# A change to a kernel

A Trainium2 kernel in Tile for eight cores. Each change is traced through the code before it is run; then its result is given, and at the end why.

## The inputs

From the reference program:

~~~python
kernel_name = 'mk_recurrent_d1_jaxref_r8_4da4af'
~~~

The reference program's inputs, by name, type and shape, before any split over the cores:

~~~text
L0_attn_x: bfloat16 [8, 512, 128]
L0_attn_Wkqv: bfloat16 [4, 128, 384]
L0_attn_Wm1: bfloat16 [4, 128, 256]
L0_attn_bm1: bfloat16 [4, 256]
L0_attn_Wm2: bfloat16 [4, 128, 128]
L0_attn_bm2: bfloat16 [4, 128]
L0_attn_gn_g: bfloat16 [4, 128]
L0_attn_gn_b: bfloat16 [4, 128]
L0_attn_Wf1: bfloat16 [4, 128, 256]
L0_attn_bf1: bfloat16 [4, 256]
L0_attn_Wf2: bfloat16 [4, 256, 128]
L0_attn_bf2: bfloat16 [4, 128]
L0_attn_ln_g: bfloat16 [4, 128]
L0_attn_ln_b: bfloat16 [4, 128]
L0_ffn_gate_w: bfloat16 [128, 8]
L0_ffn_w1: bfloat16 [8, 128, 512]
L0_ffn_b1: bfloat16 [8, 512]
L0_ffn_w2: bfloat16 [8, 512, 128]
L0_ffn_b2: bfloat16 [8, 128]
~~~

## The kernel

This version passes the check below.

~~~python
import numpy as np
import ml_dtypes
import concourse.bass as bass
import concourse.tile as tile
from concourse import mybir
from contextlib import ExitStack
BF = mybir.dt.bfloat16
FH = mybir.dt.float16
F32 = mybir.dt.float32
AF = mybir.ActivationFunctionType
OP = mybir.AluOpType
AX = mybir.AxisListType
L, S, D, NT, E = 4, 512, 128, 4, 8
ZS = 1.0 / 256.0
PS = 1.0 / 256.0
def input_shard_spec():
    return {"L0_attn_x": (("core_a", "core_b", "hbm"), None, None)}
def kernel(tc: tile.TileContext, ins: dict, outs: list) -> None:
    nc = tc.nc
    out = outs[0]
    V, A, P, T = nc.vector, nc.scalar, nc.gpsimd, nc.tensor
    eye = np.eye(128, dtype=np.float32)
    one = np.ones((128, 128), np.float32)
    tok = np.arange(512, dtype=np.float32).reshape(4, 128).T
    rn_np = (1.0 + np.sqrt(tok)) * np.sqrt(128.0) * ZS
    desc_np = np.tile(np.arange(8, 0, -1, dtype=np.float32)[None, :], (128, 4))
    cf_np = np.concatenate([rn_np, np.full((128, 4), -0.5), np.full((128, 4), 1e-5), desc_np], 1).astype(np.float32)
    blob = np.concatenate(
        [
            eye.astype(ml_dtypes.bfloat16).view(np.uint16),
            eye.astype(np.float16).view(np.uint16),
            (np.triu(one) * ZS).astype(np.float16).view(np.uint16),
            np.ascontiguousarray(cf_np).view(np.uint16),
        ],
        1,
    )
    c_d = nc.inline_tensor(np.ascontiguousarray(blob).view(np.float32), name="c_d")
    EPSM = float(1e-5 * PS * PS)
    with ExitStack() as es:
        cp = es.enter_context(tc.sbuf_pool(name="const", bufs=1))
        wk = es.enter_context(tc.sbuf_pool(name="work", bufs=2))
        sm = es.enter_context(tc.sbuf_pool(name="small", bufs=4))
        dr = es.enter_context(tc.tile_pool(name="dr", bufs=1, space=bass.MemoryType.DRAM))
        ps = es.enter_context(tc.psum_pool(name="ps", bufs=4))
        pz = es.enter_context(tc.psum_pool(name="pz", bufs=1))
        pm = es.enter_context(tc.psum_pool(name="pm", bufs=3))
        def pst(shape, dt=F32, name="c"):
            return ps.tile(shape, dt, tag="c", name=name)
        def pmt(shape, dt=F32, name="m"):
            return pm.tile(shape, dt, tag="m", name=name)
        misc = pz.tile([128, 256], F32, name="misc")
        X = cp.tile([128, 4, 128], BF, name="X")
        x_d = ins["L0_attn_x"][0]
        nc.sync.dma_start(out=X[:], in_=x_d.rearrange("(t p) d -> p t d", p=128))
        cst = cp.tile([128, blob.shape[1] // 2], F32, name="cst")
        nc.sync.dma_start(out=cst[:], in_=c_d[:])
        wkqv = [cp.tile([128, n, 384], BF, name=f"wkqv{n}") for n in (1, L - 1)]
        wm1 = [cp.tile([128, n, 256], BF, name=f"wm1{n}") for n in (1, L - 1)]
        wkqv_d = ins["L0_attn_Wkqv"].rearrange("l d f -> d l f")
        wm1_d = ins["L0_attn_Wm1"].rearrange("l d f -> d l f")
        nc.sync.dma_start(out=wkqv[0][:], in_=wkqv_d[:, 0:1, :])
        nc.sync.dma_start(out=wm1[0][:], in_=wm1_d[:, 0:1, :])
        R = cp.tile([128, 128], BF, name="R")
        rows, NR = {}, 40
        names = ["L0_attn_gn_g", "L0_attn_gn_b", "L0_attn_bf2", "L0_attn_ln_g", "L0_attn_ln_b", "L0_attn_bm2"]
        def param_rows(nms, eng):
            for nm in nms:
                r = 8 + 4 * names.index(nm)
                eng.dma_start(out=R[r : r + 4, :], in_=ins[nm][:, :])
                rows[nm] = r
        param_rows(names[3:], nc.sync)
        nc.sync.dma_start(out=R[32:40, :], in_=ins["L0_attn_bf1"].rearrange("l (h d) -> (l h) d", d=128))
        gw = cp.tile([128, 8], BF, name="gw")
        nc.sync.dma_start(out=gw[:], in_=ins["L0_ffn_gate_w"][:, :])
        XP = cp.tile([128, 4, 128], BF, name="XP")
        nc.sync.dma_start(out=XP[:], in_=x_d.rearrange("(p k) d -> p k d", k=4))
        wm2 = cp.tile([128, L, 128], BF, name="wm2")
        nc.sync.dma_start(out=wm2[:], in_=ins["L0_attn_Wm2"].rearrange("l d f -> d l f"))
        wf1 = cp.tile([128, L, 256], BF, name="wf1")
        nc.sync.dma_start(out=wf1[:], in_=ins["L0_attn_Wf1"].rearrange("l d f -> d l f"))
        wf2 = cp.tile([128, L, 2, 128], BF, name="wf2")
        nc.sync.dma_start(out=wf2[:], in_=ins["L0_attn_Wf2"].rearrange("l (h p) d -> p l h d", p=128))
        lgB = cp.tile([128, L, 128], BF, name="lgB")
        nc.sync.dma_start(out=lgB[:], in_=ins["L0_attn_ln_g"][:, :].partition_broadcast(128))
        lbB = cp.tile([128, L, 128], BF, name="lbB")
        nc.sync.dma_start(out=lbB[:], in_=ins["L0_attn_ln_b"][:, :].partition_broadcast(128))
        nc.sync.dma_start(out=wkqv[1][:], in_=wkqv_d[:, 1:L, :])
        nc.sync.dma_start(out=wm1[1][:], in_=wm1_d[:, 1:L, :])
        w1 = cp.tile([128, E, 128, 4], BF, name="w1")
        nc.sync.dma_start(out=w1[:].rearrange("p e f c -> p e (f c)"), in_=ins["L0_ffn_w1"].rearrange("e d f -> d e f"))
        w2 = cp.tile([128, E, 4, 128], BF, name="w2")
        nc.sync.dma_start(out=w2[:].rearrange("p e c d -> p e (c d)"), in_=ins["L0_ffn_w2"].rearrange("e (p c) d -> p e (c d)", p=128))
        b1r = cp.tile([8, 128, 4], BF, name="b1r")
        b2r = cp.tile([8, 128], BF, name="b2r")
        nc.sync.dma_start(out=b1r[:].rearrange("e f c -> e (f c)"), in_=ins["L0_ffn_b1"][:, :])
        nc.sync.dma_start(out=b2r[:], in_=ins["L0_ffn_b2"][:, :])
        identb = cst[:, 0:64].bitcast(BF)
        ident, upper = cst[:, 64:128].bitcast(FH), cst[:, 128:192].bitcast(FH)
        cf = cst[:, 192:236]
        rn, nhalf, epst = cf[:, 0:4], cf[:, 4:8], cf[:, 8:12]
        desc = cf[:, 12:44].rearrange("p (t e) -> p t e", e=8)
        onesb = cp.tile([128, 128], BF, name="onesb")
        invN = cp.tile([128, 128], BF, name="invN")
        inv128 = cp.tile([128, 128], BF, name="inv128")
        cent = cp.tile([128, 128], FH, name="cent")
        ones1_t = cp.tile([1, 256], FH, name="ones1")
        epsc_t = cp.tile([1, 1], FH, name="epsc")
        ones1, epsc = ones1_t[:], epsc_t[:]
        first = len(nc.cur_bb.bb.instructions)
        es.enter_context(nc.allow_low_precision(reason="rounded for the ones matmul either way"))
        wide = cp.tile([128, 256], BF, name="wide")
        V.memset(wide[:], 0.0)
        V.memset(epsc, float(np.sqrt(128 * 1e-5)))
        warm = cp.tile([1, 1], FH, name="warm")
        A.activation(out=warm[:], in_=epsc, func=AF.Gelu)
        V.memset(ones1, 1.0)
        V.memset(onesb[:], 1.0)
        V.memset(invN[:], 1.0 / 65536.0)
        V.memset(inv128[:], 1.0 / 128.0)
        P.dma_start(out=R[0:8, :], in_=ins["L0_attn_bm1"].rearrange("l (h d) -> (l h) d", d=128))
        param_rows(names[:3], P)
        def rsqrt(dst, src, n):
            P.tensor_tensor(out=dst, in0=src, in1=nhalf[:, 0:n], op=OP.pow)
        jobs, clock, banks = [], [0], [0, 0]
        class Job:
            def __init__(self, stages, deps=(), rel=None):
                self.stages, self.deps, self.rel = stages, list(deps), rel
                self.at, self.last, self.eng = 0, -1, None
                jobs.append(self)
            def step(self, budget):
                eng, cost, fn = self.stages[self.at][:3]
                need = self.stages[self.at][3:]
                if budget is None:
                    for d in need:
                        while d.at < len(d.stages):
                            d.step(None)
                else:
                    if any(d.at < len(d.stages) or d.last == clock[0] for d in need):
                        return False
                    if budget.get(eng, 0) < 0.5 * cost:
                        return False
                    if self.at and self.eng != eng and self.last == clock[0]:
                        return False
                    if not self.at:
                        if any(d.at < len(d.stages) or d.last == clock[0] for d in self.deps):
                            return False
                        if self.rel is not None and banks[0] >= 3:
                            return False
                    budget[eng] -= cost
                if not self.at and self.rel is not None:
                    banks[0] += 1
                fn()
                if self.at == self.rel:
                    if budget is None:
                        banks[0] -= 1
                    else:
                        banks[1] += 1
                self.last, self.eng = clock[0], eng
                self.at += 1
                return True
        def fill(keep=True, **budget):
            clock[0] += 1
            banks[:] = [banks[0] - banks[1], 0]
            for jb in list(jobs):
                while jb.at < len(jb.stages) and jb.step(budget):
                    pass
                if jb.at == len(jb.stages):
                    jobs.remove(jb)
            if keep:
                pulse(int(budget.get("T", 0) / 0.107))
        def force(jb):
            while jb.at < len(jb.stages):
                while not jb.at and jb.rel is not None and banks[0] - banks[1] >= 3:
                    o = next(o for o in jobs if o.rel is not None and 0 < o.at <= o.rel)
                    o.step(None)
                jb.step(None)
        def flush():
            while jobs:
                fill(T=9, V=9, A=9, P=9, keep=False)
        def pulse(n):
            for _ in range(n):
                T.matmul(misc[:, 0:256], lhsT=wide[:, 0:128], rhs=wide[:], start=True, stop=True)
        PT = cp.tile([128, 40], F32, name="PT")
        bmA = cp.tile([128, L], F32, name="bmA")
        bmG = cp.tile([128, L], F32, name="bmG")
        bmS = cp.tile([128, L], F32, name="bmS")
        ngn = cp.tile([128, L], F32, name="ngn")
        gbm = cp.tile([128, L], F32, name="gbm")
        def params():
            pt_ps = pmt([128, 64], BF, "pt_ps")
            T.transpose(pt_ps[:, 0:NR], R[0:NR, :], identb[0:NR, 0:NR])
            V.tensor_copy(out=PT[:, 0:NR], in_=pt_ps[:, 0:NR])
        def params2():
            V.tensor_scalar(out=bmG[:], in0=PT[:, 1:8:2], scalar1=0.5, scalar2=None, op0=OP.mult)
            V.tensor_scalar(out=bmA[:], in0=PT[:, 0:8:2], scalar1=PS, scalar2=None, op0=OP.mult)
        def params3():
            g = PT[:, rows["L0_attn_gn_g"] : rows["L0_attn_gn_g"] + 4]
            V.tensor_scalar(out=bmS[:], in0=PT[:, rows["L0_attn_bm2"] : rows["L0_attn_bm2"] + 4], scalar1=PS, scalar2=None, op0=OP.mult)
            V.tensor_scalar(out=ngn[:], in0=g, scalar1=-1.0, scalar2=None, op0=OP.mult)
            V.tensor_tensor(out=gbm[:], in0=g, in1=bmS[:], op=OP.mult)
        def par(nm, i):
            return PT[:, rows[nm] + i : rows[nm] + i + 1]
        AT, W1f, W2h, Wbar, Wf2c, bfr, gbb, b2c = ([None] * L for _ in range(8))
        tmp = {}
        def prep_a(l):
            def t(i):
                def f():
                    if i == 0:
                        tmp["tpw", l] = pmt([128, 3, 128], BF, "tpw")
                    T.transpose(tmp["tpw", l][:, i, :], wkqv[l > 0][:, max(l - 1, 0), i * 128 : (i + 1) * 128], identb)
                return f
            def ev():
                tmp["wT", l] = wk.tile([128, 3, 128], BF, name="wT")
                A.activation(out=tmp["wT", l][:], in_=tmp["tpw", l][:], func=AF.Copy)
            def f1():
                tmp["fold", l] = pmt([128, 384], F32, "fold")
                wT = tmp["wT", l]
                T.matmul(tmp["fold", l][:, 0:128], lhsT=wT[:, 1, :], rhs=wT[:, 0, :], start=True, stop=True)
            def f2():
                T.matmul(tmp["fold", l][:, 128:384], lhsT=tmp["wT", l][:, 2, :], rhs=wm1[l > 0][:, max(l - 1, 0), :], start=True, stop=True)
            def ev2():
                fw = cp.tile([128, 384], FH, name=f"fw{l}")
                A.activation(out=fw[:], in_=tmp["fold", l][:], func=AF.Copy)
                AT[l], W1f[l] = fw[:, 0:128], fw[:, 128:384]
            return [("T", 0.1, t(0)), ("T", 0.1, t(1)), ("T", 0.1, t(2)), ("A", 0.37, ev), ("T", 0.1, f1), ("T", 0.2, f2), ("A", 0.37, ev2)]
        def prep_b1(l):
            def h2_():
                h2 = W2h[l] = cp.tile([128, 128], BF, name=f"w2h{l}")
                ws = tmp["ws", l] = cp.tile([128, 1], F32, name=f"ws{l}")
                A.activation(out=h2[:], in_=wm2[:, l, :], func=AF.Copy, scale=0.5, accum_out=ws[:])
            def wb_():
                wb = Wbar[l] = cp.tile([128, 128], BF, name=f"wb{l}")
                A.activation(out=wb[:], in_=invN[:], func=AF.Copy, scale=tmp["ws", l][:])
            return [("A", 0.25, h2_), ("A", 0.25, wb_)]
        def prep_c(l):
            def cc_():
                cc = b2c[l] = cp.tile([128, 2], BF, name=f"b2c{l}")
                V.tensor_copy(out=cc[:, 0:1], in_=par("L0_attn_bf2", l))
                V.tensor_scalar(out=cc[:, 1:2], in0=par("L0_attn_bm2", l), scalar1=PS, scalar2=None, op0=OP.mult)
                g = gbb[l] = cp.tile([128, 1], F32, name=f"gbb{l}")
                V.tensor_tensor(out=g[:], in0=par("L0_attn_gn_b", l), in1=par("L0_attn_bf2", l), op=OP.add)
            def bp_():
                tmp["bp", l] = pmt([128, 2], F32, "bp")
                for h in range(2):
                    T.matmul(tmp["bp", l][:, h : h + 1], lhsT=wf1[:, l, h * 128 : h * 128 + 128], rhs=b2c[l][:, 0:1], start=True, stop=True)
            def br_():
                br = bfr[l] = cp.tile([128, 2], F32, name=f"bfr{l}")
                V.tensor_tensor(out=br[:], in0=PT[:, 32 + 2 * l : 34 + 2 * l], in1=tmp["bp", l][:], op=OP.subtract)
            return [("V", 0.2, cc_), ("T", 0.1, bp_), ("V", 0.07, br_)]
        def prep_b2(l):
            def rs_(h):
                def f():
                    if h == 0:
                        tmp["rs", l] = cp.tile([128, 2], F32, name=f"rs{l}")
                    junk = wk.tile([128, 128], BF, name="junk")
                    A.activation(out=junk[:], in_=wf2[:, l, h, :], func=AF.Copy, scale=-1.0 / 128, accum_out=tmp["rs", l][:, h : h + 1])
                return f
            def wc_(h):
                def f():
                    if h == 0:
                        Wf2c[l] = cp.tile([128, 2, 128], FH, name=f"wf2c{l}")
                    A.activation(out=Wf2c[l][:, h, :], in_=wf2[:, l, h, :], func=AF.Identity, bias=tmp["rs", l][:, h : h + 1])
                return f
            return [("A", 0.25, rs_(0)), ("A", 0.25, rs_(1)), ("A", 0.25, wc_(0)), ("A", 0.25, wc_(1))]
        def now(stages):
            for _, _, f in stages:
                f()
        def stats(x, name, ts):
            m = cp.tile([128, len(ts), 2], F32, name=f"mv{name}")
            sts = [sm.tile([128, 6], F32, name="st0") for _ in ts]
            for k, t in enumerate(ts):
                V.bn_stats(out=sts[k][:], in_=x[:, t, :])
            for k, t in enumerate(ts):
                V.bn_aggr(out=m[:, k, :], in_=sts[k][:])
            v = sm.tile([128, 4], F32, name="ve0")[:, 0 : len(ts)]
            V.tensor_tensor(out=v, in0=m[:, :, 1], in1=epst[:, 0 : len(ts)], op=OP.add)
            r = cp.tile([128, len(ts)], F32, name=f"rstd{name}")
            rsqrt(r[:], v, len(ts))
            return m, r
        def new_h(eng):
            h = wk.tile([128, 4, 132], FH, name="htok")
            eng.memset(h[:, :, 128:129], 1.0)
            return h
        pulse(14)
        pa0 = prep_a(0)
        now(pa0[:4])
        pulse(3)
        now(pa0[4:])
        htok = new_h(V)
        xnT = cp.tile([128, 512], FH, name="xnT")
        mr = [stats(X, f"a{hf}", (2 * hf, 2 * hf + 1)) for hf in range(2)]
        V.tensor_scalar(out=cent[:], in0=ident, scalar1=-1.0 / 128.0, scalar2=None, op0=OP.add)
        for hf in range(2):
            mv0, rstd0 = mr[hf]
            tp = pst([128, 2, 128], FH, "tp")
            for k in range(2):
                t = 2 * hf + k
                V.tensor_scalar(out=htok[:, t, 0:128], in0=X[:, t, :], scalar1=mv0[:, k, 0:1], scalar2=rstd0[:, k : k + 1], op0=OP.subtract, op1=OP.mult)
                T.transpose(tp[:, k, :], htok[:, t, 0:128], ident)
            A.activation(out=xnT[:, hf * 256 : hf * 256 + 256], in_=tp[:].rearrange("p t d -> p (t d)"), func=AF.Copy)
        mvp, rstdp = stats(XP, "p", (0, 1, 2, 3))
        xT = cp.tile([128, 512], BF, name="xT")
        xnP = cp.tile([128, 512], FH, name="xnP")
        lg = cp.tile([128, 4, 8], F32, name="lg")
        dd = cp.tile([128, 4, 8], F32, name="dd")
        m8 = cp.tile([128, 4, 8], F32, name="m8")
        sel = cp.tile([128, 4, 8], F32, name="sel")
        selb = cp.tile([128, 8, 4], BF, name="selb")
        sT32 = cp.tile([32, 128], BF, name="sT32")
        sd = dr.tile([8, 512], BF, name="sd")
        selB = cp.tile([128, 8, 512], BF, name="selB")
        sel8 = cp.tile([8, 512], BF, name="sel8")
        te = cp.tile([128, 4, 8], F32, name="te")
        dn = cp.tile([128, 4, 8], F32, name="dn")
        cw = cp.tile([128, 4], F32, name="cw")
        hcw = cp.tile([128, 4], F32, name="hcw")
        xm = cp.tile([128, 8, 512], FH, name="xm")
        hm = cp.tile([128, 4, 512], FH, name="hm")
        yacc = cp.tile([128, 4, 128], F32, name="yacc")
        ff = cp.tile([128, 4, 128], F32, name="ff")
        gg = cp.tile([128, 4, 128], F32, name="gg")
        xo = cp.tile([128, 4, 128], F32, name="xo")
        B4 = [128, 4, 8]
        def route_t():
            xp = tmp["xp"] = pmt([128, 4, 128], BF, "xp")
            for t in range(4):
                T.transpose(xp[:, t, :], XP[:, t, :], identb)
        def route_x():
            A.activation(out=xT[:], in_=tmp["xp"][:].rearrange("p t d -> p (t d)"), func=AF.Copy)
        def route_l():
            lp = tmp["lp"] = pmt([128, 5, 8], F32, "lp")
            for t in range(4):
                T.matmul(lp[:, t, :], lhsT=xT[:, t * 128 : (t + 1) * 128], rhs=gw[:], start=True, stop=True)
            T.matmul(lp[:, 4, :], lhsT=onesb[:], rhs=gw[:], start=True, stop=True)
        def route_g():
            lp = tmp["lp"]
            gsum = sm.tile([128, 8], F32, name="gsum")
            V.tensor_copy(out=gsum[:], in_=lp[:, 4, :])
            nm = sm.tile([128, 4], F32, name="nm")
            V.tensor_scalar(out=nm[:], in0=mvp[:, :, 0], scalar1=-1.0, scalar2=None, op0=OP.mult)
            for t in range(4):
                V.scalar_tensor_tensor(out=lg[:, t, :], in0=gsum[:], scalar=nm[:, t : t + 1], in1=lp[:, t, :], op0=OP.mult, op1=OP.add)
        def route_m():
            lm = sm.tile([128, 4], F32, name="lm")
            V.tensor_reduce(out=lm[:], in_=lg[:], axis=AX.X, op=OP.max)
            V.tensor_tensor(out=dd[:], in0=lg[:], in1=lm[:].unsqueeze(2).to_broadcast(B4), op=OP.subtract)
            V.scalar_tensor_tensor(out=m8[:], in0=dd[:], scalar=0.0, in1=desc, op0=OP.is_ge, op1=OP.mult)
            fm = sm.tile([128, 4], F32, name="fm")
            V.tensor_reduce(out=fm[:], in_=m8[:], axis=AX.X, op=OP.max)
            V.tensor_tensor(out=selb[:].rearrange("p e t -> p t e"), in0=m8[:], in1=fm[:].unsqueeze(2).to_broadcast(B4), op=OP.is_equal)
            V.tensor_tensor(out=sel[:], in0=m8[:], in1=fm[:].unsqueeze(2).to_broadcast(B4), op=OP.is_equal)
        def route_s():
            tmp["sp_"] = pmt([32, 128], BF, "sp_")
            T.transpose(tmp["sp_"][:], selb[:].rearrange("p e t -> p (e t)"), identb)
        def route_d():
            V.tensor_copy(out=sT32[:], in_=tmp["sp_"][:])
            nc.sync.dma_start(out=sd[:, :].rearrange("e (t p) -> (e t) p", p=128), in_=sT32[:])
            nc.sync.dma_start(out=selB[:], in_=sd[:, :].partition_broadcast(128))
            nc.sync.dma_start(out=sel8[:], in_=sd[:, :])
            V.tensor_tensor(out=dd[:], in0=dd[:], in1=rstdp[:].unsqueeze(2).to_broadcast(B4), op=OP.mult)
        def route_e():
            A.activation(out=te[:], in_=dd[:], func=AF.Tanh, scale=0.5)
        def route_w():
            V.tensor_scalar(out=dn[:], in0=te[:], scalar1=-1.0, scalar2=1.0, op0=OP.mult, op1=OP.add)
            V.reciprocal(out=dn[:], in_=dn[:])
            V.scalar_tensor_tensor(out=dn[:], in0=te[:], scalar=1.0, in1=dn[:], op0=OP.add, op1=OP.mult)
            V.tensor_reduce(out=cw[:], in_=dn[:], axis=AX.X, op=OP.add)
            V.reciprocal(out=cw[:], in_=cw[:])
            V.tensor_scalar(out=hcw[:], in0=cw[:], scalar1=0.5, scalar2=None, op0=OP.mult)
        def route_p():
            P.tensor_copy(out=xnP[:].rearrange("d (k p) -> d k p", k=4), in_=xnT[:].rearrange("d (p k) -> d k p", k=4))
        def moe_xm(e):
            eng, key, cost = (V, "V", 0.34) if e < 5 else (P, "P", 1.1)
            return [(key, cost, lambda: eng.tensor_tensor(out=xm[:, e, :], in0=xnP[:], in1=selB[:, e, :], op=OP.mult))]
        EO = [5, 0, 6, 1, 2, 7, 3, 4]
        def moe_w1(c, hf, jx):
            sl = slice(hf * 256, hf * 256 + 256)
            k = ("hp", c, hf)
            def mm(e):
                def f():
                    if e < 0:
                        tmp[k] = pmt([128, 256], F32, "hp")
                        T.matmul(tmp[k][:], lhsT=b1r[:, :, c], rhs=sel8[:, sl], start=True, stop=False)
                    else:
                        T.matmul(tmp[k][:], lhsT=w1[:, e, :, c], rhs=xm[:, e, sl], start=False, stop=(e == EO[-1]))
                return f
            ev = lambda: A.activation(out=hm[:, c, sl], in_=tmp[k][:], func=AF.Gelu)
            return [("T", 0.12, mm(-1))] + [("T", 0.12, mm(e), jx[e]) for e in EO] + [("A", 0.27, ev)]
        def moe_w2(e, hf):
            ts = slice(2 * hf, 2 * hf + 2)
            key = ("yp", e, hf)
            def mm(k, c):
                def f():
                    t = 2 * hf + k
                    if (k, c) == (0, 0):
                        tmp[key] = pmt([128, 2, 128], F32, "yp")
                    T.matmul(tmp[key][:, k, :], lhsT=hm[:, c, t * 128 : (t + 1) * 128], rhs=w2[:, e, c, :], start=(c == 0), stop=(c == 3))
                return f
            def ev():
                if e == 0:
                    V.tensor_copy(out=yacc[:, ts, :], in_=tmp[key][:])
                else:
                    V.copy_predicated(yacc[:, ts, :], sel[:, ts, e].unsqueeze(2).to_broadcast([128, 2, 128]).bitcast(mybir.dt.uint32), tmp[key][:])
            return [("T", 0.06, mm(k, c)) for k in range(2) for c in range(4)] + [("V", 0.34, ev)]
        def moe_end(hf):
            ts = slice(2 * hf, 2 * hf + 2)
            key = ("e", hf)
            def b():
                tmp[key] = pmt([128, 2, 128], F32, "bp2")
                for k in range(2):
                    t = 2 * hf + k
                    T.matmul(tmp[key][:, k, :], lhsT=sel8[:, t * 128 : (t + 1) * 128], rhs=b2r[:], start=True, stop=True)
            def f():
                V.tensor_tensor(out=ff[:, ts, :], in0=yacc[:, ts, :], in1=tmp[key][:], op=OP.add)
            def th(k):
                def g():
                    t = 2 * hf + k
                    if k == 0:
                        tmp["tg", hf] = cp.tile([128, 2, 128], F32, name=f"tg{hf}")
                    A.activation(out=tmp["tg", hf][:, k, :], in_=ff[:, t, :], func=AF.Tanh, scale=hcw[:, t : t + 1])
                return g
            def g1():
                V.tensor_tensor(out=ff[:, ts, :], in0=ff[:, ts, :], in1=hcw[:, ts].unsqueeze(2).to_broadcast([128, 2, 128]), op=OP.mult)
            def g2():
                V.scalar_tensor_tensor(out=gg[:, ts, :], in0=tmp["tg", hf][:], scalar=1.0, in1=ff[:, ts, :], op0=OP.add, op1=OP.mult)
            return [("T", 0.1, b), ("V", 0.34, f), ("A", 0.3, th(0)), ("A", 0.3, th(1)), ("V", 0.34, g1), ("V", 0.34, g2)]
        def queue_jobs():
            Job([("V", 0.8, route_w)])
            def prep(l):
                preps[l] = [Job(prep_a(l), rel=6), Job(prep_b1(l)), Job(prep_c(l), rel=2), Job(prep_b2(l))]
            prep(1)
        def queue_moe():
            jx = [Job(moe_xm(e)) for e in range(E)]
            preps[2] = [Job(prep_a(2), rel=6), Job(prep_b1(2)), Job(prep_c(2), rel=2), Job(prep_b2(2))]
            j1 = [[Job(moe_w1(c, hf, jx), rel=9) for c in range(4)] for hf in range(2)]
            preps[3] = [Job(prep_a(3), rel=6), Job(prep_b1(3)), Job(prep_c(3), rel=2), Job(prep_b2(3))]
            for hf in range(2):
                j2 = [Job(moe_w2(e, hf), deps=j1[hf], rel=8) for e in range(E)]
                Job(moe_end(hf), deps=j2, rel=1)
        fin, preps = {}, {}
        def evac(eng, dst, src):
            if eng is A:
                A.activation(out=dst, in_=src, func=AF.Copy)
            else:
                V.tensor_copy(out=dst, in_=src)
        def layer(l, hT, htok):
            last = l == L - 1
            for jb in preps.get(l, ()):
                force(jb)
            HS = [slice(0, 256), slice(256, 512)]
            TS = [slice(t * 128, t * 128 + 128) for t in range(4)]
            qT = wk.tile([128, 512], FH, name="qT")
            for hf in range(2):
                qp = pst([128, 256], F32, "qp")
                T.matmul(qp[:], lhsT=AT[l], rhs=hT[:, HS[hf]], start=True, stop=True)
                evac(A if hf == 0 else V, qT[:, HS[hf]], qp[:])
                if l == 0:
                    pulse(2)
            Hp = pst([128, 3, 129], F32, "Hp")
            Hs = wk.tile([128, 3, 132], FH, name="Hs")
            sT = wk.tile([128, 4, 128], FH, name="sT")
            zs = wk.tile([128, 4, 128], FH, name="zs")
            rT = wk.tile([128, 512], FH, name="rT")
            hb = wk.tile([128, 512], FH, name="hb")
            def gram(c, t):
                T.matmul(Hp[:, c, :], lhsT=htok[:, t, 0:128], rhs=htok[:, t, 0:129], start=(t == 0), stop=(t == c))
            sps = []
            def score(hf):
                sp = pst([128, 260], F32, "sp")
                sps.append(sp)
                for k in range(2):
                    t = 2 * hf + k
                    T.matmul(sp[:, k * 128 : k * 128 + 128], lhsT=hT[:, TS[t]], rhs=qT[:, TS[t]], start=True, stop=True)
                V.tensor_tensor(out=sT[:, 2 * hf : 2 * hf + 2, :], in0=sp[:, 0:256].rearrange("p (k i) -> p k i", k=2), in1=upper.unsqueeze(1).to_broadcast([128, 2, 128]), op=OP.mult)
            for c, t in ((0, 0), (1, 0), (1, 1), (2, 0), (2, 1)):
                gram(c, t)
            score(0)
            gram(2, 2)
            A.activation(out=Hs[:, :, 0:129], in_=Hp[:], func=AF.Copy, scale=ZS)
            score(1)
            if l == 0:
                route_t()
                params()
                route_x()
            else:
                fill(T=0.5, V=0.34, A=0.3)
            if l:
                for hf in range(2):
                    P.tensor_scalar(out=hb[:, HS[hf]], in0=hT[:, HS[hf]], scalar1=gbb[l][:], scalar2=None, op0=OP.add)
            if l == 0:
                route_p()
            tq = sps[1][:, 256:260]
            zps = [None, None]
            def zmm(o, t, c0, c1):
                if t:
                    T.matmul(o, lhsT=qT[:, TS[t]], rhs=Hs[:, t - 1, c0:c1], start=True, stop=False)
                T.matmul(o, lhsT=sT[:, t, :], rhs=htok[:, t, c0:c1], start=(t == 0), stop=True)
            def zmain(hf):
                zps[hf] = pst([128, 256], F32, "zp")
                for k in range(2):
                    zmm(zps[hf][:, k * 128 : k * 128 + 128], 2 * hf + k, 0, 128)
            def zevac(hf):
                evac(A, zs[:, 2 * hf : 2 * hf + 2, :], zps[hf][:, 0:256].rearrange("p (k e) -> p k e", k=2))
            zmain(0)
            zevac(0)
            for t in range(4):
                zmm(tq[:, t : t + 1], t, 128, 129)
            c1_ = sm.tile([128, 4], F32, name="c1")
            V.tensor_tensor(out=c1_[:], in0=tq, in1=rn, op=OP.max)
            cc = sm.tile([128, 4], F32, name="cc")
            V.scalar_tensor_tensor(out=cc[:], in0=tq, scalar=-1.0, in1=c1_[:], op0=OP.mult, op1=OP.max)
            rc = sm.tile([128, 4], F32, name="rc")
            V.reciprocal(out=rc[:], in_=cc[:])
            zmain(1)
            zevac(1)
            dgs = [wk.tile([128, 128], FH, name="dg", bufs=4) for _ in range(4)]
            for t in range(4):
                V.tensor_scalar(out=dgs[t][:], in0=ident, scalar1=rc[:, t : t + 1], scalar2=None, op0=OP.mult)
            if l == 0:
                params2()
            fill(T=0.6 if l else 0.8, A=0.55)
            for hf in range(2):
                rp = pst([128, 2, 128], F32, "rp")
                for k in range(2):
                    t = 2 * hf + k
                    T.matmul(rp[:, k, :], lhsT=zs[:, t, :], rhs=dgs[t][:], start=True, stop=True)
                evac(A if hf == 0 else V, rT[:, HS[hf]], rp[:].rearrange("p k i -> p (k i)"))
            if l == 0:
                now(prep_b1(0))
                params3()
                pc0 = prep_c(0)
                now(pc0[:1])
                for hf in range(2):
                    P.tensor_scalar(out=hb[:, HS[hf]], in0=hT[:, HS[hf]], scalar1=gbb[l][:], scalar2=None, op0=OP.add)
                route_l()
                route_g()
                fill(T=0.5)
            else:
                fill(T=0.5, V=0.68, P=3.0, A=0.27)
            pp = wk.tile([128, 512], FH, name="pp")
            pab = sm.tile([128, 2], BF, name="pab")
            eab = sm.tile([128, 2], BF, name="eab")
            gps, aps, mps = [], [], []
            for hf in range(2):
                for lst, h in ((gps, 1), (aps, 0)):
                    o = pst([128, 256], F32, "ga")
                    T.matmul(o[:], lhsT=W1f[l][:, h * 128 : h * 128 + 128], rhs=rT[:, HS[hf]], start=True, stop=True)
                    lst.append(o)
                th = wk.tile([128, 256], FH, name="th")
                A.activation(out=th[:], in_=gps[hf][:], func=AF.Tanh, bias=bmG[:, l : l + 1], scale=0.5)
                ab = wk.tile([128, 256], FH, name="ab")
                A.activation(out=ab[:], in_=aps[hf][:], func=AF.Identity, bias=bmA[:, l : l + 1], scale=PS)
                w = wk.tile([128, 256], FH, name="w")
                V.scalar_tensor_tensor(out=w[:], in0=gps[hf][:], scalar=PT[:, 2 * l + 1 : 2 * l + 2], in1=ab[:], op0=OP.add, op1=OP.mult)
                V.scalar_tensor_tensor(out=pp[:, HS[hf]], in0=th[:], scalar=1.0, in1=w[:], op0=OP.add, op1=OP.mult, accum_out=pab[:, hf : hf + 1])
            if l == 0:
                now(prep_b2(0)[:2])
                queue_jobs()
            fill(T=1.2, A=0.5)
            mm = None
            for hf in range(2):
                mp = pst([128, 256], F32, "mp")
                mps.append(mp)
            fps = [pst([128, 260], F32, "fp")]
            mm = fps[0][:, 256:258]
            for hf in range(2):
                mp = mps[hf]
                T.matmul(mp[:], lhsT=W2h[l][:], rhs=pp[:, HS[hf]], start=True, stop=True)
                if hf == 0:
                    fill(T=0.3, **({"V": 0.34} if l else {}))
                sq = wk.tile([128, 256], BF, name="sq")
                A.activation(out=sq[:], in_=mp[:], func=AF.Square, bias=bmS[:, l : l + 1], accum_out=eab[:, hf : hf + 1])
            T.matmul(mm[:, 0:1], lhsT=inv128[:], rhs=b2c[l][:, 1:2], start=True, stop=False)
            for k in range(2):
                T.matmul(mm[:, 0:1], lhsT=Wbar[l][:], rhs=pab[:, k : k + 1], start=False, stop=(k == 1))
            if l == 0:
                route_m()
            ms = sm.tile([128, 2], F32, name="ms")
            V.tensor_copy(out=ms[:, 0:1], in_=mm[:, 0:1])
            V.tensor_scalar(out=ms[:, 1:2], in0=ms[:, 0:1], scalar1=ms[:, 0:1], scalar2=EPSM, op0=OP.mult, op1=OP.subtract)
            mg = sm.tile([128, 1], F32, name="mg")
            V.tensor_scalar(out=mg[:], in0=ms[:, 0:1], scalar1=ngn[:, l : l + 1], scalar2=gbm[:, l : l + 1], op0=OP.mult, op1=OP.add)
            if l == 0:
                fill(T=0.6)
                route_s()
            else:
                fill(T=0.6)
            for hf in range(2):
                T.matmul(mm[:, 1:2], lhsT=invN[:], rhs=eab[:, hf : hf + 1], start=(hf == 0), stop=(hf == 1))
            vv = sm.tile([128, 1], F32, name="vv")
            V.tensor_scalar(out=vv[:], in0=mm[:, 1:2], scalar1=ms[:, 1:2], scalar2=None, op0=OP.subtract)
            rr = sm.tile([128, 1], F32, name="rr")
            rsqrt(rr[:], vv[:], 1)
            if l == 0:
                now(prep_b2(0)[2:])
            us = []
            for hf in range(2):
                u = wk.tile([128, 256], F32, name="u")
                A.activation(out=u[:], in_=mps[hf][:], func=AF.Identity, bias=mg[:], scale=par("L0_attn_gn_g", l))
                us.append(u)
            if l == 0:
                now(pc0[1:])
                route_d()
            if l == 0:
                route_e()
                fill(T=0.8)
            else:
                fill(T=0.9, V=0.68, A=0.55)
            y = wk.tile([128, 512], FH, name="y")
            gl = [wk.tile([128, 512], FH, name=f"gl{h}") for h in range(2)]
            for hf in range(2):
                V.scalar_tensor_tensor(out=y[:, HS[hf]], in0=us[hf][:], scalar=rr[:], in1=hb[:, HS[hf]], op0=OP.mult, op1=OP.add)
                for h in range(2):
                    fp = (fps.pop() if fps else pst([128, 256], F32, "fp"))[:, 0:256]
                    T.matmul(fp, lhsT=wf1[:, l, h * 128 : (h + 1) * 128], rhs=y[:, HS[hf]], start=True, stop=True)
                    A.activation(out=gl[h][:, HS[hf]], in_=fp, func=AF.Gelu, bias=bfr[l][:, h : h + 1])
            dps = []
            for hf in range(2):
                dp = pst([128, 2, 129], F32, "dp")
                for k in range(2):
                    T.matmul(dp[:, k, 128:129], lhsT=ones1[:, 0:128], rhs=epsc, start=True, stop=True)
                dps.append(dp)
            fill(T=0.7, V=1.4, A=0.65, P=0.6)
            nh = new_h(P) if not last else None
            hTn = wk.tile([128, 512], FH, name="hT") if not last else None
            rss = []
            for hf in range(2):
                dp = dps[hf]
                for k in range(2):
                    t = 2 * hf + k
                    sl = slice(t, 512, 4) if last else TS[t]
                    T.matmul(dp[:, k, 0:128], lhsT=y[:, sl], rhs=cent[:], start=True, stop=False)
                    T.matmul(dp[:, k, 0:128], lhsT=gl[0][:, sl], rhs=Wf2c[l][:, 0, :], start=False, stop=False)
                    T.matmul(dp[:, k, 0:128], lhsT=gl[1][:, sl], rhs=Wf2c[l][:, 1, :], start=False, stop=True)
                ve = sm.tile([128, 2], F32, name="ve")
                for k in range(2):
                    sq = wk.tile([128, 129], BF, name="sq2")
                    A.activation(out=sq[:], in_=dp[:, k, :], func=AF.Square, scale=float(1.0 / np.sqrt(128.0)), accum_out=ve[:, k : k + 1])
                rs = sm.tile([128, 2], F32, name="rsd")
                rsqrt(rs[:], ve[:], 2)
                rss.append(rs)
            if last:
                fill(keep=False, T=1.5, V=1.0, A=0.6)
                lb2 = lbB[:, l, :].unsqueeze(1).to_broadcast([128, 2, 128])
                for hf in range(2):
                    hs2 = slice(2 * hf, 2 * hf + 2)
                    for k in range(2):
                        t = 2 * hf + k
                        V.scalar_tensor_tensor(out=xo[:, t, :], in0=dps[hf][:, k, 0:128], scalar=rss[hf][:, k : k + 1], in1=lgB[:, l, :], op0=OP.mult, op1=OP.mult)
                    P.tensor_tensor(out=xo[:, hs2, :], in0=xo[:, hs2, :], in1=lb2, op=OP.add)
                    fill(keep=False, T=1.5, V=1.0, A=0.6)
                flush()
                for hf in range(2):
                    hs2 = slice(2 * hf, 2 * hf + 2)
                    V.tensor_tensor(out=xo[:, hs2, :], in0=xo[:, hs2, :], in1=gg[:, hs2, :], op=OP.mult)
                    V.tensor_tensor(out=fin["mine"][hf][:], in0=xo[:, hs2, :], in1=XP[:, hs2, :], op=OP.add)
                return None, None
            fill(T=1.2, V=0.68, A=0.9)
            lgp, lbp = par("L0_attn_ln_g", l), par("L0_attn_ln_b", l)
            for hf in range(2):
                hs2 = slice(2 * hf, 2 * hf + 2)
                xg = wk.tile([128, 2, 128], FH, name="xg")
                V.tensor_tensor(out=xg[:], in0=dps[hf][:, :, 0:128], in1=rss[hf][:].unsqueeze(2).to_broadcast([128, 2, 128]), op=OP.mult)
                tp = pst([128, 2, 128], FH, "tp")
                for k in range(2):
                    T.transpose(tp[:, k, :], xg[:, k, :], ident)
                tf = tp[:].rearrange("p t d -> p (t d)")
                xq = wk.tile([128, 2, 128], FH, name="xq")
                V.tensor_tensor(out=xq[:], in0=xg[:], in1=lgB[:, l, :].unsqueeze(1).to_broadcast([128, 2, 128]), op=OP.mult)
                if hf == 0:
                    A.activation(out=hTn[:, HS[hf]], in_=tf, func=AF.Identity, bias=lbp, scale=lgp)
                else:
                    V.tensor_scalar(out=hTn[:, HS[hf]], in0=tf, scalar1=lgp, scalar2=lbp, op0=OP.mult, op1=OP.add)
                P.tensor_tensor(out=nh[:, hs2, 0:128], in0=xq[:], in1=lbB[:, l, :].unsqueeze(1).to_broadcast([128, 2, 128]), op=OP.add)
            if l == 0:
                queue_moe()
                fill(T=0.5, P=3.3, A=0.4)
            else:
                fill(T=0.3, A=0.55)
            return hTn, nh
        fin["mine"] = [cp.tile([128, 2, 128], BF, name=f"mine{i}") for i in range(2)]
        hT = xnT
        for l in range(L):
            hT, htok = layer(l, hT, htok)
        prev = {}
        for i in list(nc.cur_bb.bb.instructions)[first:]:
            if i.engine not in [e.engine for e in (V, A, P, T)]:
                continue
            if i.engine in prev:
                tc.add_manual_dep(i, prev[i.engine], mybir.DependencyInfo(mybir.DependencyClass.NoSync, mybir.DependencyReason.DATA), reason="order")
            prev[i.engine] = i.name
        mine = fin["mine"]
        every = [cp.tile([128, 8, 256], BF, name=f"every{i}") for i in range(2)]
        with tc.collective(replica_groups=[list(range(8))], shared_outs=[every[0][:], every[1][:]], sems=2) as cc:
            for i in range(2):
                cc.remote_dma_broadcast_einops(every[i][:], mine[i][:].rearrange("p t d -> p (t d)"), remote_sem=cc.sems[i], repeat="R p f -> S p R f")
            for i in range(2):
                cc.wait_inc(cc.sems[i], 16, acquire=[every[i][:]])
        for i in range(2):
            nc.sync.dma_start(
                out=out[:, :, :].rearrange("r (p k) d -> p r k d", k=4)[:, :, 2 * i : 2 * i + 2, :],
                in_=every[i][:].rearrange("p r (k d) -> p r k d", d=128),
            )
~~~

## The check

Each version is built for the chip and then run in the instruction-level simulator with its race detector on. The run must end, and the outputs must be finite and agree with the reference within bounds. A version can fail by a data race, a semaphore race, a deadlock, NaN or inf, wrong values, a read of memory that it has not written, or a refusal by the build. The simulator fills memory that was never written with NaN and refuses most reads of bytes that still belong to an earlier tile. Tile gives a tile its slot at its first write; tiles of one tag take their slots in the order in which the code first writes them, while other ready work may be reordered; a deadlock over slots is found when the kernel is built. The race detector takes semaphore waits and drains, with what follows from them, as order. Queue order serves between TensorE's matmuls and transposes, except in the row-tile case below; on another engine it does not order a compute instruction's write after an earlier compute instruction's read, whatever the distance. It also counts as data races, when nothing orders them, two engines on one PSUM bank and 32-partition quadrant, reads included; two matmuls from different row tiles of one tiling mode into one bank and quadrant; and two Pool instructions in which different Q7 cores both read or both write the same 16 partitions, the cores being counted from each operand's start partition. A wait on an engine's compute instruction covers its earlier compute instructions. Most reads of SBUF or PSUM bytes last written under another tensor's name are refused, padding included.

## Change 1, to the kernel above

~~~diff
--- before.py
+++ after.py
@@ -121,6 +121,7 @@
         param_rows(names[:3], P)
         def rsqrt(dst, src, n):
             P.tensor_tensor(out=dst, in0=src, in1=nhalf[:, 0:n], op=OP.pow)
+        NB = [2]
         jobs, clock, banks = [], [0], [0, 0]
         class Job:
             def __init__(self, stages, deps=(), rel=None):
@@ -144,7 +145,7 @@
                     if not self.at:
                         if any(d.at < len(d.stages) or d.last == clock[0] for d in self.deps):
                             return False
-                        if self.rel is not None and banks[0] >= 3:
+                        if self.rel is not None and banks[0] >= NB[0]:
                             return False
                     budget[eng] -= cost
                 if not self.at and self.rel is not None:
@@ -170,7 +171,7 @@
                 pulse(int(budget.get("T", 0) / 0.107))
         def force(jb):
             while jb.at < len(jb.stages):
-                while not jb.at and jb.rel is not None and banks[0] - banks[1] >= 3:
+                while not jb.at and jb.rel is not None and banks[0] - banks[1] >= NB[0]:
                     o = next(o for o in jobs if o.rel is not None and 0 < o.at <= o.rel)
                     o.step(None)
                 jb.step(None)
@@ -373,19 +374,18 @@
             eng, key, cost = (V, "V", 0.34) if e < 5 else (P, "P", 1.1)
             return [(key, cost, lambda: eng.tensor_tensor(out=xm[:, e, :], in0=xnP[:], in1=selB[:, e, :], op=OP.mult))]
         EO = [5, 0, 6, 1, 2, 7, 3, 4]
-        def moe_w1(c, hf, jx):
-            sl = slice(hf * 256, hf * 256 + 256)
-            k = ("hp", c, hf)
+        def moe_w1(c, jx):
+            k = ("hp", c)
             def mm(e):
                 def f():
                     if e < 0:
-                        tmp[k] = pmt([128, 256], F32, "hp")
-                        T.matmul(tmp[k][:], lhsT=b1r[:, :, c], rhs=sel8[:, sl], start=True, stop=False)
+                        tmp[k] = pmt([128, 512], F32, "hp")
+                        T.matmul(tmp[k][:], lhsT=b1r[:, :, c], rhs=sel8[:], start=True, stop=False)
                     else:
-                        T.matmul(tmp[k][:], lhsT=w1[:, e, :, c], rhs=xm[:, e, sl], start=False, stop=(e == EO[-1]))
+                        T.matmul(tmp[k][:], lhsT=w1[:, e, :, c], rhs=xm[:, e, :], start=False, stop=(e == EO[-1]))
                 return f
-            ev = lambda: A.activation(out=hm[:, c, sl], in_=tmp[k][:], func=AF.Gelu)
-            return [("T", 0.12, mm(-1))] + [("T", 0.12, mm(e), jx[e]) for e in EO] + [("A", 0.27, ev)]
+            ev = lambda: A.activation(out=hm[:, c, :], in_=tmp[k][:], func=AF.Gelu)
+            return [("T", 0.23, mm(-1))] + [("T", 0.23, mm(e), jx[e]) for e in EO] + [("A", 0.48, ev)]
         def moe_w2(e, hf):
             ts = slice(2 * hf, 2 * hf + 2)
             key = ("yp", e, hf)
@@ -429,13 +429,14 @@
             def prep(l):
                 preps[l] = [Job(prep_a(l), rel=6), Job(prep_b1(l)), Job(prep_c(l), rel=2), Job(prep_b2(l))]
             prep(1)
+            prep(2)
+            prep(3)
         def queue_moe():
+            NB[0] = 3
             jx = [Job(moe_xm(e)) for e in range(E)]
-            preps[2] = [Job(prep_a(2), rel=6), Job(prep_b1(2)), Job(prep_c(2), rel=2), Job(prep_b2(2))]
-            j1 = [[Job(moe_w1(c, hf, jx), rel=9) for c in range(4)] for hf in range(2)]
-            preps[3] = [Job(prep_a(3), rel=6), Job(prep_b1(3)), Job(prep_c(3), rel=2), Job(prep_b2(3))]
-            for hf in range(2):
-                j2 = [Job(moe_w2(e, hf), deps=j1[hf], rel=8) for e in range(E)]
+            j1 = [Job(moe_w1(c, jx), rel=9) for c in range(4)]
+            for hf in range(2):
+                j2 = [Job(moe_w2(e, hf), deps=j1, rel=8) for e in range(E)]
                 Job(moe_end(hf), deps=j2, rel=1)
         fin, preps = {}, {}
         def evac(eng, dst, src):
@@ -599,8 +600,8 @@
                 A.activation(out=u[:], in_=mps[hf][:], func=AF.Identity, bias=mg[:], scale=par("L0_attn_gn_g", l))
                 us.append(u)
             if l == 0:
+                route_d()
                 now(pc0[1:])
-                route_d()
             if l == 0:
                 route_e()
                 fill(T=0.8)
~~~

### Trace

**Step 1. The diff, hunk by hunk.**
- `NB = [2]`: a mutable cap replaces the literal 3 in `Job.step` and in `force`. It concerns PSUM pool `pm`, tag "m", 3 slots.
- `moe_w1(c, jx)`: the token-half index goes. Tile `hp` becomes `[128, 512]` F32, and the matmuls read all of `sel8` and `xm[:, e, :]`. One Gelu writes `hm[:, c, :]`. Costs become 0.23 and 0.48.
- `queue_jobs`: `prep(2)` and `prep(3)` now join in layer 0.
- `queue_moe`: sets `NB[0] = 3`, drops the preps of 2 and 3, and makes `j1` a flat list of 4 jobs.
- Layer 0: `route_d()` moves ahead of `now(pc0[1:])`.

**Step 2. Do the new `moe_w1` operands fit?** 512 F32 values are 2048 bytes, which is exactly one bank; the Trainium skill's PSUM page sets that limit for one matmul output. `lhsT=b1r[:, :, c]` is 8 partitions by 128 columns and `rhs=sel8[:]` is `[8, 512]`, so K matches at 8. `w1[:, e, :, c]` is 128 by 128 and `xm[:, e, :]` is `[128, 512]`. The first matmul has `start=True` and the eight over `EO` have `start=False`, with `stop` at e = 4. No second group enters that bank, since each `hp` has its own slot. The Gelu reads `[128, 512]` and writes `hm[:, c, :]` of shape `[128, 512]`. No use of `sl` or of `hf` remains inside the function.

**Step 3. Stage count against `rel=9`.** Stage 0 is the bias, stages 1 to 8 are the experts, and stage 9 is the Gelu. `rel=9` still names the reader that closes the bank. In `moe_w2`, `deps=j1` is now a list of four jobs, each writing all 512 tokens of one c. All of `hm` is therefore traced before any `moe_w2` starts. `step(None)` skips `deps`, but `force` calls it on another job only where `0 < o.at`, and such a job has already met its deps.

**Step 4. Is everything that prep 2 and 3 read in place in layer 0?** `prep_a` reads `wkqv[1]` and `wm1[1]`, loaded by sync DMAs at the top. `prep_c` reads `PT` through `par`; `params()` filled it, and `queue_jobs()` comes after `params3()`. `rows` is filled for all six names. `prep_b1` and `prep_b2` read `wm2`, `wf2` and `invN`, all written earlier. The names `fw{l}`, `ws{l}` and so on are distinct per l.

**Step 5. Slots of tag "m" through layer 0, by hand.** The end of the code chains each engine in traced order with `add_manual_dep`. So a new "m" tile must find at most two others whose last reader is not yet traced, or a cycle can form.
- `pt_ps`, `xp` and `lp` are read before `queue_jobs`.
- `fill(T=1.2, A=0.5)`: a1 (`prep_a(1)`) does three transposes and stops at the engine change. b1(1) takes A 0.5. a2 does its three transposes. `banks[0]` is 2, so a3 is refused.
- `fill(T=0.3)` and `fill(T=0.6)`: a1 and a2 wait for A, so nothing moves. Open: tpw1 and tpw2.
- `route_s()` takes `sp_`, the third slot.
- Would `bp` of `pc0` be a fourth open tile? In the old order it would: tpw1, tpw2, `sp_`, `bp`. In the new order `route_d()` first traces `V.tensor_copy(out=sT32[:], in_=tmp["sp_"][:])`, so `sp_` is closed and `bp` takes its slot.

The matmul of `bp` then waits for that V copy. The V copy stands behind `vv`, whose matmuls precede `bp` on T, and nothing there waits for `bp`. No cycle.

**Step 6. The rest of layer 0.**
- `fill(T=0.8)`: nothing moves.
- `fill(T=0.7, V=1.4, A=0.65, P=0.6)`: `route_w` takes V 0.8, after `route_e` wrote `te`. a1 `ev` leaves A at 0.28. c1 is refused with `banks[0]` = 2. b2(1) takes one stage, and a2 `ev` lacks A.
- `fill(T=1.2, V=0.68, A=0.9)`: a1 `f1` and `f2` open fold1 after tpw1 has closed. b2(1) takes its other three stages and leaves A at 0.15. a2 is refused and b1(2) starts. Open: fold1 and tpw2.
- `queue_moe` raises the cap to 3. In `fill(T=0.5, P=3.3, A=0.4)`, a1 `ev2` closes fold1, and a3 starts with `banks[0]` 2 to 3. P runs xm 5, 6 and 7, and `moe_w1` is refused at 3. Open: tpw2 and tpw3.

**Step 7. Start of layer 1, `force`.** a1, b1(1) and b2(1) are done. For c1, `banks[0] - banks[1]` is 3 − 1 = 2, below 3, so it starts. `bp` is the third open tile and `br_` closes it. No inline `pmt` call occurs in layers 1 to 3, so from here only jobs take slots and the cap of 3 equals the pool.

**Step 8. Can the cap change upset the counting?** The number of open jobs is `banks[0] - banks[1]` throughout. A release in `fill` adds to `banks[1]` and a forced one subtracts from `banks[0]`. Inside `fill` the test uses `banks[0]` alone, which only over-counts. In `force`, `next(o ...)` finds a job whenever three are open, since an open job has `0 < at <= rel`. If that job is a `moe_w1`, its `need` loop drives `jx[e]` to the end first; an xm job has one stage and no needs.

**Step 9. Is `wT` with 2 slots over-subscribed?** It lives from `ev` to `f2`. a1's `f2` is traced in the last fill before `queue_moe`, before a2's `ev`. In layer 1, `fill(T=0.5, V=0.34, A=0.3)` runs a2 `ev`. The next fill, with A = 0.55, runs a2 `f1` and `f2` and then a3 `ev`. At most two are live.

**Step 10. Order of the expert merge.** `yacc` must get e = 0 by `tensor_copy` before e = 1 by `copy_predicated`. `fill` visits jobs in list order and e = 0 gets T and V first, so its `ev` is traced no later than the others'. That is untouched by the flat `j1`.

**Step 11. Does moving `route_d` reorder any data?** It writes `sT32`, starts the three DMAs and scales `dd`. `pc0[1:]` touches only `bp`, `wf1`, `b2c`, `PT` and `bfr`. `route_e` still follows and reads the scaled `dd`. The DMA chain through `sd` is the same tile traffic, ordered by Tile.

**Step 12. Termination.** `flush` gives 9 of each budget per fill. Every started stage costs at most 1.1, and `banks` is reconciled on each call, so the four `moe_w1`, the sixteen `moe_w2` and both `moe_end` jobs drain before `gg` is read.

**Step 13. Weighing.** No fault was met. The arithmetic is the old sum over a wider free dimension. The riskiest new access is the `bp` write with tpw1 and tpw2 both open; the `tensor_copy` from `tmp["sp_"]` in the moved `route_d()` closes it. A miscounted budget that leaves a fourth tile open is the remaining risk, and it would show as a slot deadlock. The forecast is a pass.

Verdict before the run: it passes the check (chance of passing: 87 in 100).

### Result

The version passed the check.

## Why change 1 passed

A near version deadlocked:

~~~text
concourse.bass_interp.DeadlockException: Deadlock detected!
Tile bp_504 (needed by I-505, InstMatmult from kernel.py::246) is waiting for a slot of tag 'm' of pool 'pm' (bufs=3); all of that tag's slots are held by sp__489, tpw_439, tpw_448.
If the tiles on a line above must be live at the same time, raise bufs= for their tag or give some of them another tag.
Core 0, ins I-506, InstMatmult from kernel.py::246 deadlocked waiting for instruction I-505, InstMatmult from kernel.py::246 to start in instruction I-506
Core 0, ins I-508, InstTensorTensor from kernel.py::249 deadlocked waiting for instruction I-505, InstMatmult from kernel.py::246 to complete in instruction I-508
[cut]
~~~

From that version to this one:

~~~diff
--- before.py
+++ after.py
@@ -601,6 +601,6 @@
                 us.append(u)
             if l == 0:
+                route_d()
                 now(pc0[1:])
-                route_d()
             if l == 0:
                 route_e()
~~~

Layer 0 is the tight place. Tag "m" of pool `pm` has 3 slots. With the preps of layers 2 and 3 queued early, `fill(T=1.2, A=0.5)` opens two `tpw` tiles. Their copies on ScalarE are traced only in later fills, because `Job.step` refuses a job that would change engine within one fill, and `fill(T=0.3)`, `fill(T=0.6)` and `fill(T=0.8)` give no A budget. The cap `NB = [2]` counts jobs only; `route_s()` then takes the third slot directly, as `sp_`.

`now(pc0[1:])` also calls `pmt` directly, for `bp`. In this version `route_d()` runs first, and its `V.tensor_copy(out=sT32[:], in_=tmp["sp_"][:])`, the only reader of `sp_`, is traced before `bp` is first written. So `bp` gets that slot.

The near version traces `bp` first, and its message names the three holders: `sp__489, tpw_439, tpw_448`. I-508, the tensor_tensor of `br_`, waits for I-505. `add_manual_dep` chains each engine in traced order, so the `sT32` copy would stand behind I-508. The cut message does not name that copy; it is the likely closing edge.

The deciding rule comes from the code and the message: under this forced order, a tile's last reader must not stand, in its engine's chain, behind an instruction that waits for a tile that needs its slot.

On a chip. No chip run of this version is shown, and a pass in the simulator leaves that open.

The trace in hindsight. The forecast was right. Step 5 decided it: tpw1, tpw2 and `sp_` fill the tag, and the moved copy closes `sp_` before `bp`. The near version's message names the same three holders.

One step is false. Step 9 says "The next fill, with A = 0.55, runs a2 `f1` and `f2` and then a3 `ev`". There b1(2) takes 0.25, leaving 0.30, and b2(2) takes 0.25, leaving 0.05. a3's `ev` needs 0.185, so it is refused. Its conclusion stands: at most two `wT` are live.

Recounted, the budgets of steps 5 and 6 hold. The pass settles step 13's doubt about a fourth open tile. No step rested on left-out lines.

To carry over. When jobs are queued earlier beside code that takes the same pool's slots directly, list the open tiles at each direct first write. Check that, in an engine order forced by the code, the last reader of the slot to be reused is traced before it.
